# Four-batch transformer: channel attention, routed GELU feed-forward, rotary attention, ternary layer

A Trainium2 kernel in raw Bass, and a series of changes to it. Each change is traced through the code, then its result is given.

The kernel keeps four batches of `x` in SBUF and takes them through a context attention with two layer norms, a router and a GELU feed-forward, then a rotary attention, an output projection and a ternary layer. Most matrix operands are split into high and low `F32R` parts, and `three` lists three products per term, which `product` sums in PSUM. In the first phase each `a_iteration(j, more)` finishes batch `j` while it prepares the next batches; the tensor, scalar, vector and gpsimd engines each run their own copy of the loop. A layer norm numbered `n` passes from `bn_stats` and `bn_aggr` on the vector engine through `rstd_of(n)` on gpsimd to `ln_apply(n, ...)` on the scalar engine. Counting semaphores order everything: each normalisation adds 4 to `ln_stats`, `ln_agg` and `ln_xn` (which starts at 1) and 1 to `ln_rstd`.

## The inputs

The reference program's inputs, by name, type and shape:

~~~text
x: float32 [4, 512, 512]
ctx_1024: float32 [4, 512, 256]
fside_BxSx2_0: float32 [4, 512, 2]
L0_xattn_Wq: float32 [128, 256]
L0_xattn_bq: float32 [128]
L0_xattn_Wk: float32 [128, 256]
L0_xattn_bk: float32 [128]
L0_ffn_router_weight: float32 [512]
L0_ffn_router_bias: float32 [1]
L0_ffn_w1: float32 [512, 2048]
L0_ffn_b1: float32 [2048]
L0_ffn_w2: float32 [2048, 512]
L0_ffn_b2: float32 [512]
L1_xattn_Wq: float32 [512, 512]
L1_xattn_Wkv: float32 [256, 1024]
L1_xattn_Wout: float32 [512, 512]
L1_xattn_bout: float32 [512]
L1_ffn_weight: float32 [512, 512]
L1_ffn_bias: float32 [512]
~~~

## The kernel

This version passes the check below. Parts that the changes do not touch are left out, as marked.

~~~python
from contextlib import ExitStack
import concourse.bass as bass
import concourse.mybir as mybir
import numpy as np
F32 = mybir.dt.float32
F32R = mybir.dt.float32r
ACT = mybir.ActivationFunctionType
ALU = mybir.AluOpType
AX = mybir.AxisListType
P = 128
B, S, D = 4, 512, 512
C = 256
DQK = 128
DFF = 2048
H, HD = 32, 16
NT = S // P
KF = D // P
KC = C // P
FB = DFF // 512
W = 512
LN_EPS = 1e-5
TERNARY_EPS = 1e-10
ROPE_BASE = 10000.0
HALF = 4
QUADS = H // 4
PAIRS = 2
ROW_MAX = 48
RING = 4
NQ = B * QUADS
A_PER = 18
A_RING = 3
E_BANK = 4
def attention_step(s):
    order = []
    for slot in range(8):
        order.append(("M", s + 2, 2 * slot))
        if slot % 2 == 0:
            order.append(("S", s + 3, slot // 2))
        if slot == 1:
            order.append(("AV", s - 1, NT - 1))
        if slot in (3, 5, 7):
            order.append(("AV", s, slot // 2 - 1))
        order.append(("M", s + 2, 2 * slot + 1))
        order.append(("QK", s, slot))
        if slot == 2:
            order.append(("R", s + 1, 0))
        if slot == 4:
            order.append(("O", s - 1, 0))
    return [e for e in order if 0 <= e[1] < NQ]
V_NUMBER = {}
# ... lines 51 to 56 left out
C2_LOOPS = (NQ - 4) // C2_BODY
C2_TAIL = range(1 + C2_BODY * C2_LOOPS, NQ + 1)
V_PER = 18 * C2_BODY
def build(nc, t):
    with ExitStack() as ctx:
        def sb(name, shape, dt=F32, stack=ctx):
            return stack.enter_context(nc.sbuf_tensor(name, shape, dt))
        def sem(name):
            return ctx.enter_context(nc.semaphore(name))
        banks = ctx.enter_context(nc.psum_tensor("banks", [P, 8, W], F32))
        bank = [banks[:, i, :] for i in range(8)]
        x = sb("x", [P, B * NT, D])
        ident = sb("ident_sb", [P, P])
        b1 = sb("b1_sb", [P, DFF // P])
        rb = sb("rb_sb", [P, 1])
        minus_rb = sb("minus_rb", [P, 1])
        router = sb("router", [P, B * NT])
        mv = sb("mv", [P, NT, 2])
        stats = sb("stats", [P, 2, NT, 6])
        rstd = sb("rstd", [P, NT])
        minus_half = sb("minus_half", [P, NT])
        shift = sb("shift", [P, NT])
        small = sb("small", [P, 5 * NT])
        scl = sb("scl", [P, 4])
        cosd = sb("cosd", [P, B * NT, 2 * HALF, 2])
        sind = sb("sind", [P, B * NT, 2 * HALF, 2])
        ones = cosd[:].rearrange("p t f e -> p (t f e)")[:, 0:P]
        ab = ExitStack()
        x2h = sb("x2h", [P, B, KF, S], F32R, ab)
        x2l = sb("x2l", [P, B, KF, S], F32R, ab)
        ph_a = ExitStack()
        ct = sb("ct", [P, KC, S], F32, ph_a)
        cth = sb("cth", [P, KC, S], F32R, ph_a)
        ctl = sb("ctl", [P, KC, S], F32R, ph_a)
        qh, ql, kh, kl = (sb(n, [P, S], F32R, ph_a) for n in ("qh", "ql", "kh", "kl"))
        wqk = sb("wqk", [P, 2, KC, DQK], F32, ph_a)
        wqkh = sb("wqkh", [P, 2, KC, DQK], F32R, ph_a)
        wqkl = sb("wqkl", [P, 2, KC, DQK], F32R, ph_a)
        att = sb("att", [P, NT, S], F32, ph_a)
        xn1 = sb("xn1", [P, NT, D], F32, ph_a)
        sb("phase_a_pad", [P, 3, D], F32, ph_a)
        xn2 = sb("xn2", [P, NT, D], F32, ph_a)
# ... lines 99 to 169 left out
        ftl = sb("ftl", [P, KF, S], F32R)
        ld_const, ld_x, ld_ct = sem("ld_const"), sem("ld_x"), sem("ld_ct")
        tab, tab_sin = sem("tab"), sem("tab_sin")
        wqk_hi, wqk_lo = sem("wqk_hi"), sem("wqk_lo")
        ln_stats, ln_agg, ln_eps, ln_pow, ln_rstd, ln_xn = (
            sem("ln_" + n) for n in ("stats", "agg", "eps", "pow", "rstd", "xn"))
        ct_hi, ct_lo = sem("ct_hi"), sem("ct_lo")
# ... lines 177 to 199 left out
        def f32(ap):
            return ap.bitcast(F32)
        def r32(ap):
            return ap.bitcast(F32R)
        STARTED = tuple((s, 1) for s in (f1_gelu, f2_free, g_lo, g_hi, q_ready, rope_done, dt_lo, ln_xn)) + (
            (q_free, 4), (v_copied, 4))
        N_CONST = 10
        def wait_apart(eng, sem_, value):
            value = eng.to_reg(value)
            eng.wait_ge(ld_const, 16 * N_CONST)
            eng.wait_ge(sem_, value)
        def three(ah, al, bh, bl):
            return ((ah, bh), (ah, bl), (al, bh))
        A_HEAD = HI_HEAD = 12
        HI_PER = A_PER - NT
        def a_first(j):
            return A_HEAD + A_PER * j
        def hi_first(j):
            return HI_HEAD + HI_PER * j
        A_TAIL = a_first(B - 2) + A_PER - 2
        HI_TAIL = hi_first(B - 2) + HI_PER - 2
        A_ALL = A_TAIL + 2 * NT
        def xm_bank(i):
            return bank[E_BANK + 2 + i if i < 2 else i]
        def o_first(b):
            return 16 * b - 8
        def tile_of(b, i):
            return x[:, bass.ds(NT * b + i, 1), :].rearrange("p o n -> p (o n)")
        @block.sync
        def _(sp):
# ... lines 230 to 236 left out
            for b in range(B):
                if b:
                    sp.wait_ge(ct_lo, b)
                sp.dma_start(ct[:], t["ctx"][b].rearrange("(k p) n -> p k n", p=P)).then_inc(ld_ct, 16)
                sp.dma_start(x[:, NT * b:NT * (b + 1), :], t["x"][b].rearrange("(i p) d -> p i d", p=P)).then_inc(ld_x, 16)
                sp.wait_ge(ld_x, 16 * (b + 1))
            sp.wait_ge(a_free, a_first(B - 2) + 12)
            def wait_slot(n):
                if n >= 4:
                    sp.wait_ge(w_hi, 2 * (n - 3))
                    sp.wait_ge(w_lo, 2 * (n - 3))
# ... lines 248 to 265 left out
            def max_rows(it, q):
                sp.wait_ge(v_free, V_NUMBER["R", q, 0] + 1 + (V_PER * it if it is not None else 0))
                for pr in range(PAIRS):
                    for hp in range(2):
                        row = 4 * pr + 2 * hp
                        sp.dma_start(f32(qst[64 * hp + ROW_MAX:64 * hp + ROW_MAX + 2, q % RING, pr, :]),
                                     mrow[row:row + 2, q % 2, :]).then_inc(mx_dma, 16)
# ... lines 273 to 293 left out
            for b in range(B):
                sp.wait_ge(o_free, o_first(b + 1) + 16 if b < B - 1 else 16 * B)
                sp.dma_start(t["out"][b].rearrange("(i p) d -> p i d", p=P), x[:, b * NT:(b + 1) * NT, :]).then_inc(st_out, 16)
            sp.wait_ge(st_out, 16 * B)
        @block.tensor
        def _(pe):
            def transposes(dst_bank, src, rows=P):
                for i in range(NT):
                    last = pe.transpose(dst_bank[0:rows, i * P:(i + 1) * P], src(i), ident[:])
                return last
            def product(dst, terms):
                for n, (a_, b_) in enumerate(terms):
                    last = pe.matmul(dst, a_, b_, start=(n == 0), stop=(n == len(terms) - 1))
                return last
# ... lines 308 to 310 left out
            def a_freed(n):
                if not isinstance(n, int) or n > 0:
                    pe.wait_ge(a_free, n)
            def queries_keys(b, n0, n):
                pe.wait_ge(ct_hi, b + 1)
                pe.wait_ge(ct_lo, b + 1)
                if not isinstance(b, int) or b:
                    pe.wait_ge(e_exp, NT * b)
                for j in range(2):
                    product(bank[E_BANK + j], [m for k in range(KC) for m in three(
                        wqkh[:, j, k, :], wqkl[:, j, k, :], cth[:, k, :], ctl[:, k, :])]).then_inc(a_ready, 1)
            def energies(b, n, after=True):
                pe.wait_ge(a_free, n)
                for i in range(NT):
                    rows = slice(i * P, (i + 1) * P)
                    if after and i >= 2:
                        a_freed(n + 4 + i - 2 + 1)
                    product(bank[E_BANK + i], three(qh[:, rows], ql[:, rows], kh[:], kl[:])).then_inc(e_ready, 1)
            def transposed(src, ready, value, n0, n, before=NT):
                pe.wait_ge(ready, value)
                for k in range(KF):
                    a_freed(n0 + n + k - before + 1)
                    transposes(bank[k], lambda i: src[:, i, k * P:(k + 1) * P]).then_inc(a_ready, 1)
            def ln_att(b, n0, tiles):
                for i in tiles:
                    rows = slice(i * P, (i + 1) * P)
                    if i < 2:
                        pe.wait_ge(e_exp, NT * (b + 1))
                    else:
                        a_freed(n0 + i - NT + 1)
                    product(xm_bank(i), [m for k in range(NT) for m in three(
                        xth[:, k, rows], xtl[:, k, rows], atth[:, k, :], attl[:, k, :])]).then_inc(a_ready, 1)
            def a_iteration(j, more):
                n0 = a_first(j)
                pe.wait_ge(a_free, n0 - 6)
                ln_att(j, n0, (0, 1))
                energies(j + 1, n0 - 4)
                ln_att(j, n0, (2, 3))
                transposed(xn1, ln_xn, 1 + NT * (2 * j + 2), n0, 4)
                transposed(att, e_att, NT * (j + 2), n0, 8)
                if more:
                    queries_keys(j + 2, n0, 12)
                transposed(xn2, ln_xn, 1 + NT * (2 * j + 3), n0, *((14, 6) if more else (12, 4)))
# ... lines 354 to 361 left out
            a_iteration(B - 2, False)
            pe.wait_ge(a_free, A_TAIL - 4)
            ln_att(B - 1, A_TAIL, range(NT))
            transposed(xn2, ln_xn, 1 + NT * 2 * B, A_TAIL, 4)
            pe.wait_ge(a_free, A_ALL)
            pe.wait_ge(e_exp, NT * B)
            for fb in range(FB):
# ... lines 369 to 371 left out
                with pe.Fori(0, B) as b:
# ... lines 373 to 381 left out
                    for f in range(4):
                        pe.wait_ge(g_hi, 1 + 4 * it + f + 1)
                        pe.wait_ge(g_lo, 1 + 4 * it + f + 1)
                        for i in range(NT):
# ... lines 386 to 390 left out
                            if f == 3:
                                last.then_inc(f2_ready, 1)
            pe.wait_ge(f2_free, 1 + 4 * B * FB)
            pe.wait_ge(w_hi, 8 * (FB + 1))
            pe.wait_ge(w_lo, 8 * (FB + 1))
            with pe.Fori(0, B) as b:
                def keys_values(half, i):
                    rows = slice(i * P, (i + 1) * P)
                    cols = slice(half * D, (half + 1) * D)
                    product(bank[i], [m for k in range(KC) for m in three(
                        dth[:, k, rows], dtl[:, k, rows], wkvh[:, k, cols], wkvl[:, k, cols])]).then_inc(q_ready, 1)
# ... lines 402 to 418 left out
            def event(it, kind, q, n):
                def wait(sem_, first, per):
                    if it is not None:
                        pe.wait_ge(sem_, first + per * it)
                    elif first > 0:
                        pe.wait_ge(sem_, first)
                def v_bank():
                    number = V_NUMBER[kind, q, n]
                    wait(v_free, number - 1, V_PER)
                    return bank[6 + number % 2]
# ... lines 429 to 446 left out
                elif kind == "QK":
# ... lines 448 to 452 left out
                    for hp in range(2):
                        r = 64 * hp
                        last = pe.matmul(bank[2 * (gi % 2) + hp], kst[r:r + 64, ring, pr, kt * P:(kt + 1) * P],
                                         qst[r:r + 64, ring, pr, :], start=True, stop=True)
                    last.then_inc(lt_ready, 1)
                elif kind == "AV":
                    if n == 0:
# ... lines 460 to 462 left out
                    for h in range(4):
                        gi = 8 * q + 2 * n + h // 2
                        last = pe.matmul(bank[4][32 * h:32 * h + HD + 1, :], va[:, q % 2, n, h, :],
                                         wt[:, gi % 4, h % 2, :], start=(n == 0), stop=(n == NT - 1))
                    last.then_inc(av_done, 1)
                else:
                    wait(ot_done, q + 1, C2_BODY)
# ... lines 470 to 493 left out
            def transpose_att(b):
                pe.wait_ge(at_copy, b + 1)
                for k in range(KF):
                    transposes(bank[k], lambda i: atok[:, i, k * P:(k + 1) * P]).then_inc(o_ready, 1)
            def transpose_ln(b):
                pe.wait_ge(ln_xn, 1 + NT * (3 * B + b + 1))
                for k in range(KF):
                    transposes(bank[4 + k], lambda i: ftok[:, i, k * P:(k + 1) * P]).then_inc(o_ready, 1)
            def out_projection(freed):
                pe.wait_ge(o_free, freed)
                for i in range(NT):
                    rows = slice(i * P, (i + 1) * P)
                    product(bank[i], [m for k in range(KF) for m in three(
                        ath[:, k, rows], atl[:, k, rows], woh[:, k, :], wol[:, k, :])]).then_inc(o_ready, 1)
            def feed_forward(freed):
                pe.wait_ge(o_free, freed)
                for i in range(NT):
                    rows = slice(i * P, (i + 1) * P)
                    product(bank[4 + i], [m for k in range(KF) for m in (
                        (fth[:, k, rows], tern[:, k, :]), (ftl[:, k, rows], tern[:, k, :]))]).then_inc(o_ready, 1)
            transpose_att(0)
            out_projection(KF)
            with pe.Fori(1, B) as b:
                n0 = o_first(b)
                pe.wait_ge(ln_agg, NT * (3 * B + b))
                transpose_att(b)
                pe.wait_ge(o_free, n0)
# ... lines 521 to 527 left out
        def _(act):
            def ln_apply(n, b, dst):
                act.wait_ge(ln_rstd, n + 1)
                for i in range(NT):
                    act.activation(dst[:, i, :], tile_of(b, i), ACT.Identity, scale=rstd[:, i:i + 1],
                                   bias=shift[:, i:i + 1]).then_inc(ln_xn, 1)
            act.wait_ge(ld_const, 16 * N_CONST)
            act.activation(wqkh[:], wqk[:], ACT.Copy).then_inc(wqk_hi, 1)
            def split_ct(b):
                act.wait_ge(ld_ct, 16 * (b + 1))
                act.activation(cth[:], ct[:], ACT.Copy).then_inc(ct_hi, 1)
            def a_group(n0, n, b_):
                act.wait_ge(a_ready, n0 + n + 1)
                return bank[b_]
            def hi_qk(n0, n):
                for j, dst in enumerate((qh, kh)):
                    act.activation(dst[:], a_group(n0, n + j, E_BANK + j), ACT.Identity, bias=bqk[:, j:j + 1]).then_inc(a_hi, 1)
            def exps(b):
                for i in range(NT):
                    act.wait_ge(e_max, NT * b + i + 1)
                    act.activation(att[:, i, :], bank[E_BANK + i], ACT.Exp, bias=nmax[:, i:i + 1],
                                   accum_out=rsum[:, i:i + 1]).then_inc(e_exp, 1)
            def normalise(b):
                for i in range(NT):
                    act.wait_ge(e_rec, NT * b + i + 1)
                    act.activation(att[:, i, :], att[:, i, :], ACT.Copy, scale=small[:, 12 + i:13 + i]).then_inc(e_att, 1)
            def hi_x2(b, n0, n):
                hi_parts(lambda k: x2h[:, bass.ds(b, 1), k, :].rearrange("p o n -> p (o n)"), n0, n)
            def hi_parts(dst, n0, n):
                for k in range(KF):
                    act.activation(dst(k), a_group(n0, n + k, k), ACT.Copy).then_inc(a_hi, 1)
            def router_exp(b):
                act.wait_ge(rt_z, NT * (b + 1))
                act.activation(small[:, NT:2 * NT], small[:, 0:NT], ACT.Exp, scale=-1.0,
                               bias=minus_rb[:, 0:1]).then_inc(rt_exp, 1)
            act.wait_ge(tab, 8)
            for n, dst in ((0, cosd), (1, sind)):
                a_ = ang[:, n].rearrange("p t a f -> p t (a f)")
                act.activation(dst[:, :, :, 0], a_, ACT.Sin, scale=1.0 if n == 0 else -1.0).then_inc(tab_sin, 1)
                act.activation(dst[:, :, :, 1], a_, ACT.Sin).then_inc(tab_sin, 1)
            split_ct(0)
            ln_apply(0, 0, xn1)
            hi_qk(0, 0)
            split_ct(1)
            exps(0)
            hi_parts(lambda k: xth[:, k, :], 0, 2)
            normalise(0)
            hi_parts(lambda k: atth[:, k, :], 0, 6)
            hi_qk(0, 10)
            ln_apply(1, 1, xn1)
            def a_iteration(j, more):
                n0 = a_first(j)
                if more:
                    split_ct(j + 2)
                exps(j + 1)
                normalise(j + 1)
                hi_parts(lambda k: xth[:, k, :], n0, 4)
                ln_apply(2 * j + 2, j, xn2)
                hi_parts(lambda k: atth[:, k, :], n0, 8)
                if more:
                    hi_qk(n0, 12)
                hi_x2(j, n0, 14 if more else 12)
                router_exp(j)
                if more:
                    ln_apply(2 * j + 3, j + 2, xn1)
            with act.Fori(0, B - 2) as j:
                a_iteration(j, True)
            a_iteration(B - 2, False)
            ln_apply(2 * B - 1, B - 1, xn2)
            hi_x2(B - 1, A_TAIL, 4)
            router_exp(B - 1)
            act.wait_ge(a_free, A_ALL)
            for fb in range(FB):
                with act.Fori(0, B) as b:
                    it = b + fb * B
                    act.wait_ge(g_lo, 1 + 4 * it)
                    act.wait_ge(g_hi, 1 + 4 * it)
                    for f in range(4):
                        act.wait_ge(f1_ready, 4 * it + f + 1)
                        act.activation(g[:, f, :], bank[f], ACT.Gelu_apprx_tanh,
                                       bias=b1[:, 4 * fb + f:4 * fb + f + 1]).then_inc(f1_gelu, 1)
            act.wait_ge(f2_free, 1 + 4 * B * FB)
            def split_dt(b):
                act.wait_ge(dt_ld, 16 * (b + 1))
                act.activation(dth[:], dt_[:], ACT.Copy).then_inc(dt_hi, 1)
            def c1_batch(b, more):
                for k in range(KF):
                    act.wait_ge(q_ready, 1 + 16 * b + 4 + k + 1)
                    act.activation(yth[:, k, :], bank[4 + k], ACT.Copy).then_inc(q_hi, 1)
                for i in range(NT):
                    act.wait_ge(q_ready, 1 + 16 * b + 8 + i + 1)
                    act.activation(vr[:, bass.ds(QUADS * b, QUADS), i, :],
                                   bank[i].rearrange("p (q n) -> p q n", q=QUADS), ACT.Copy).then_inc(v_copied, 1)
                if more:
                    split_dt(b + 1)
                    ln_apply(2 * B + 1 + b, b + 1, tok)
            split_dt(0)
            ln_apply(2 * B, 0, tok)
            with act.Fori(0, B - 1) as b:
                c1_batch(b, True)
            c1_batch(B - 1, False)
            def event(it, kind, q, n):
                def wait(sem_, first, per):
                    if it is not None:
                        act.wait_ge(sem_, first + per * it)
                    elif first > 0:
                        act.wait_ge(sem_, first)
# ... lines 635 to 664 left out
            def copy_att(b):
                act.activation(atok[:].rearrange("p i (q n) -> p i q n", q=QUADS),
                               qr[:, bass.ds(QUADS * b, QUADS), :, :].rearrange("p q i n -> p i q n"),
                               ACT.Copy).then_inc(at_copy, 1)
            def hi_o(dst, n0, first_bank):
                for k in range(KF):
                    act.wait_ge(o_ready, n0 + k + 1)
                    act.activation(dst[:, k, :], bank[first_bank + k], ACT.Copy).then_inc(o_hi, 1)
            act.wait_ge(v_free, len(V_NUMBER))
            copy_att(0)
            hi_o(ath, 0, 0)
            copy_att(1)
            ln_apply(3 * B, 0, ftok)
            with act.Fori(1, B - 1) as b:
                hi_o(ath, o_first(b), 0)
                hi_o(fth, o_first(b) + 4, 4)
                copy_att(b + 1)
                ln_apply(3 * B + b, b, ftok)
            hi_o(ath, o_first(B - 1), 0)
            hi_o(fth, o_first(B - 1) + 4, 4)
            ln_apply(4 * B - 1, B - 1, ftok)
            hi_o(fth, 16 * B - 8, 4)
        @block.vector
        def _(dve):
            def ln_aggregate(n, slot=0):
                for i in range(NT):
                    if isinstance(n, int):
                        if n and i == 0:
                            dve.wait_ge(ln_rstd, n)
                        dve.wait_ge(ln_stats, NT * n + i + 1)
                    else:
                        if i == 0:
                            wait_apart(dve, ln_rstd, n)
                        wait_apart(dve, ln_stats, NT * n + i + 1)
                    dve.bn_aggr(mv[:, i, :], stats[:, slot, i, :]).then_inc(ln_agg, 1)
            def ln_tiles(b, slot):
                for i in range(NT):
                    dve.bn_stats(stats[:, slot, i, :], tile_of(b, i)).then_inc(ln_stats, 1)
            def ln_statistics(n, b, slot=0):
                ln_tiles(b, slot)
                ln_aggregate(n, slot)
            def low_parts(dst, dst_hi, h0, h):
                for k in range(KF):
                    dve.wait_ge(a_hi, h0 + h + k + 1)
                    dve.tensor_tensor(dst(k), bank[k], f32(dst_hi(k)), ALU.subtract).then_inc(a_free, 1)
            def low_qk(h0, h):
                for j, (dst, dst_hi) in enumerate(((ql, qh), (kl, kh))):
                    dve.wait_ge(a_hi, h0 + h + j + 1)
                    dve.scalar_tensor_tensor(dst[:], bank[E_BANK + j], bqk[:, j:j + 1], f32(dst_hi[:]),
                                             ALU.add, ALU.subtract).then_inc(a_free, 1)
            def maxima(b):
                for i in range(NT):
                    dve.wait_ge(e_ready, NT * b + i + 1)
                    dve.tensor_reduce(nmax[:, i:i + 1], bank[E_BANK + i], AX.X, ALU.max, negate=True).then_inc(e_max, 1)
            def reciprocals(b):
                for i in range(NT):
                    dve.wait_ge(e_exp, NT * b + i + 1)
                    dve.reciprocal(small[:, 12 + i:13 + i], rsum[:, i:i + 1]).then_inc(e_rec, 1)
            def add_att(b, n0, tiles):
                for i in tiles:
                    dve.wait_ge(a_ready, n0 + i + 1)
                    dve.tensor_tensor(tile_of(b, i), xm_bank(i), tile_of(b, i), ALU.add).then_inc(a_free, 1)
            def new_statistics(b, n0, tiles):
                for i in tiles:
                    if isinstance(b, int):
                        dve.wait_ge(a_free, n0 + i + 1)
                    else:
                        wait_apart(dve, a_free, n0 + i + 1)
                    dve.bn_stats(stats[:, 0, i, :], tile_of(b, i)).then_inc(ln_stats, 1)
            def router_scores(b):
                dve.wait_ge(ln_xn, 1 + NT * ((2 * B if isinstance(b, int) and b == B - 1 else 2 * b + 3)))
                for i in range(NT):
                    if i:
                        dve.wait_ge(rt_z, NT * b + i)
                    dve.tensor_tensor_reduce(scratch[:], xn2[:, i, :], rw[:], 1.0, 0.0, ALU.mult, ALU.add,
                                             small[:, i:i + 1]).then_inc(rt_z, 1)
            def router_weight(b):
                dve.wait_ge(rt_exp, b + 1)
                dve.tensor_scalar(small[:, 2 * NT:3 * NT], small[:, NT:2 * NT], 1.0, None, ALU.add).then_inc(rt_den, 1)
                dve.wait_ge(rt_den, b + 1)
                dve.reciprocal(router[:, bass.ds(NT * b, NT)], small[:, 2 * NT:3 * NT])
                dve.reciprocal(small[:, 4 * NT:5 * NT], small[:, 2 * NT:3 * NT]).then_inc(rt_w, 1)
            dve.wait_ge(ld_const, 16 * N_CONST)
            dve.tensor_scalar(minus_rb[:], rb[:], -1.0, None, ALU.mult)
            two_pi = 2 * np.pi
            c1 = 6.28125
            c2 = float(np.round((two_pi - c1) * 2.0 ** 20)) / 2.0 ** 20
# ... lines 752 to 762 left out
            dve.wait_ge(tab, 3)
            dve.tensor_scalar(turns[:], turns[:], magic, None, ALU.subtract).then_inc(tab, 1)
            for n, c in enumerate((c1, c2, c3)):
                dve.wait_ge(tab, 4 + n)
                dve.scalar_tensor_tensor(both, turns[:], -c, both, ALU.mult, ALU.add).then_inc(tab, 1)
            dve.wait_ge(tab, 7)
            dve.tensor_scalar(both, both, 3.1415925, -3.1415925, ALU.min, ALU.max).then_inc(tab, 1)
            def split_hi(fb, c):
                dve.wait_ge(w_ld, 32 * (4 * fb + c + 1))
                for j, dst in enumerate((w1h, w2h)):
                    dve.tensor_copy(dst[fb % 2][:, bass.ds(c, 1), :], wst[:, bass.ds(c, 1), j, :]).then_inc(w_hi, 1)
            dve.wait_ge(ld_x, 16)
            ln_statistics(0, 0)
            low_qk(0, 0)
            maxima(0)
            reciprocals(0)
            low_parts(lambda k: xtl[:, k, :], lambda k: xth[:, k, :], 0, 2)
            low_parts(lambda k: attl[:, k, :], lambda k: atth[:, k, :], 0, 6)
            dve.wait_ge(ld_x, 32)
            ln_statistics(1, 1, 1)
            low_qk(0, 10)
            def a_iteration(j, more):
                n0, h0 = a_first(j), hi_first(j)
                add_att(j, n0, (0, 1))
                maxima(j + 1)
                reciprocals(j + 1)
                new_statistics(j, n0, (0, 1))
                for i in (2, 3):
                    add_att(j, n0, (i,))
                    new_statistics(j, n0, (i,))
                ln_aggregate(2 * j + 2)
                if more:
                    wait_apart(dve, ld_x, 16 * (j + 3))
                    ln_tiles(j + 2, 1)
                low_parts(lambda k: xtl[:, k, :], lambda k: xth[:, k, :], h0, 0)
                low_parts(lambda k: attl[:, k, :], lambda k: atth[:, k, :], h0, 4)
                if more:
                    ln_aggregate(2 * j + 3, 1)
                    low_qk(h0, 8)
                h = 10 if more else 8
                x2_j = lambda m: (lambda k: m[:, bass.ds(j, 1), k, :].rearrange("p o n -> p (o n)"))
                router_scores(j)
                low_parts(x2_j(x2l), x2_j(x2h), h0, h)
                router_weight(j)
            with dve.Fori(0, B - 2) as j:
                a_iteration(j, True)
            a_iteration(B - 2, False)
            last = B - 1
            for i in range(NT):
                add_att(last, A_TAIL, (i,))
                new_statistics(last, A_TAIL, (i,))
            ln_aggregate(2 * B - 1)
            for c in range(4):
                split_hi(0, c)
            router_scores(last)
            low_parts(lambda k: x2l[:, last, k, :], lambda k: x2h[:, last, k, :], HI_TAIL, 0)
            router_weight(last)
            for fb in range(FB):
                with dve.Fori(0, B) as b:
                    it = b + fb * B
                    for f in range(4):
                        dve.wait_ge(f1_gelu, 1 + 4 * it + f + 1)
                        dve.tensor_copy(gh[:, f, :], g[:, f, :]).then_inc(g_hi, 1)
                    if fb:
                        dve.wait_ge(f2_ready, 4 * B * fb)
                    else:
                        dve.wait_ge(x_b2, NT * B)
                    split_hi(fb + 1, b)
                    for i in range(NT):
                        dve.wait_ge(f2_ready, 4 * it + i + 1)
                        dve.scalar_tensor_tensor(tile_of(b, i), bank[4 + i], router[:, bass.ds(NT * b + i, 1)],
                                                 tile_of(b, i), ALU.mult, ALU.add).then_inc(f2_free, 1)
            dve.wait_ge(f2_free, 1 + 4 * B * FB)
            dve.wait_ge(w_lo, 8 * (FB + 1))
            ln_statistics(2 * B, 0)
            def rotate(b, c0, bank0, dst, slot0):
                for i in range(NT):
# ... lines 840 to 850 left out
                    for e in range(2):
                        last = dve.tensor_tensor(r2[:, :, :, e], z2[:, :, :, 1 - e],
                                                 sin_i[:, :, :, e].to_broadcast([P, H, 2 * HALF]), ALU.mult)
                    last.then_inc(q_free, 1)
            def c1_batch(b, more):
                rotate(b, 0, 0, kr, 0)
                for k in range(KF):
                    dve.wait_ge(q_hi, KF * b + k + 1)
                    dve.tensor_tensor(ytl[:, k, :], bank[4 + k], f32(yth[:, k, :]), ALU.subtract).then_inc(q_free, 1)
                if more:
                    ln_statistics(2 * B + 1 + b, b + 1)
                rotate(b, 12, 4, qr, NT)
            with dve.Fori(0, B - 1) as b:
# ... lines 864 to 868 left out
            def event(it, kind, q, n):
                def wait(sem_, first, per):
                    if it is not None:
                        dve.wait_ge(sem_, first + per * it)
                    elif first > 0:
                        dve.wait_ge(sem_, first)
# ... lines 875 to 887 left out
                elif kind == "R":
                    dve.tensor_copy(mrow[:, q % 2, :], src[0:8, :]).then_inc(v_free, 1)
                else:
                    o = src.rearrange("p (i h r) -> p i h r", i=NT, h=4)
                    dve.reciprocal(rinv[:, q % 2], o[:, :, :, HD]).then_inc(o_rinv, 1)
                    wait(o_rinv, q + 1, C2_BODY)
                    dst = qr[:, q, :, :] if it is None else qr[:, bass.ds(q + C2_BODY * it, 1), :, :].rearrange(
                        "p o i n -> p (o i) n")
                    dve.tensor_tensor(dst.rearrange("p i (h d) -> p i h d", h=4), o[:, :, :, 0:HD],
# ... lines 897 to 927 left out
            def low_o(dst, dst_hi, h, first_bank):
                for k in range(KF):
                    dve.wait_ge(o_hi, h + k + 1)
                    dve.tensor_tensor(dst[:, k, :], bank[first_bank + k], f32(dst_hi[:, k, :]), ALU.subtract).then_inc(o_free, 1)
            def add_out(b, n):
                for i in range(NT):
                    dve.wait_ge(bo_done, NT * b + i + 1)
                    dve.wait_ge(o_ready, n + i + 1)
                    dve.tensor_tensor(tile_of(b, i), bank[i], tile_of(b, i), ALU.add).then_inc(o_free, 1)
            def normed(b, n):
                if isinstance(b, int):
                    dve.wait_ge(o_free, n)
                else:
                    wait_apart(dve, o_free, n)
                ln_statistics(3 * B + b, b)
            def add_ff(b, n):
                for i in range(NT):
                    dve.wait_ge(x_bias, NT * b + i + 1)
                    dve.wait_ge(o_ready, n + i + 1)
                    dve.scalar_tensor_tensor(tile_of(b, i), bank[4 + i], scl[:, 3:4], tile_of(b, i),
                                             ALU.mult, ALU.add).then_inc(o_free, 1)
            low_o(atl, ath, 0, 0)
# ... lines 950 to 961 left out
        def _(pool):
            def rstd_of(n):
                if isinstance(n, int):
                    pool.wait_ge(ln_agg, NT * (n + 1))
                    pool.wait_ge(ln_xn, 1 + NT * n)
                else:
                    wait_apart(pool, ln_agg, NT * (n + 1))
                    wait_apart(pool, ln_xn, 1 + NT * n)
                pool.tensor_scalar(shift[:], mv[:, :, 0], -1.0, 0.0, ALU.mult, ALU.add)
                pool.tensor_scalar(rstd[:], mv[:, :, 1], LN_EPS, 1.0, ALU.add, ALU.mult).then_inc(ln_eps, 1)
                pool.wait_ge(ln_eps, n + 1)
                pool.tensor_tensor(rstd[:], rstd[:], minus_half[:], ALU.pow).then_inc(ln_pow, 1)
                pool.wait_ge(ln_pow, n + 1)
                pool.tensor_tensor(shift[:], shift[:], rstd[:], ALU.mult).then_inc(ln_rstd, 1)
# ... lines 976 to 978 left out
            def split_ct(b):
                pool.wait_ge(ct_hi, b + 1)
                pool.tensor_tensor(ctl[:], ct[:], f32(cth[:]), ALU.subtract).then_inc(ct_lo, 1)
            def residual(b, n):
                for i in range(NT):
                    if isinstance(b, int):
                        pool.wait_ge(ln_xn, 1 + NT * n + i + 1)
                    else:
                        wait_apart(pool, ln_xn, 1 + NT * n + i + 1)
                    pool.tensor_tensor(tile_of(b, i), tile_of(b, i), xn2[:, i, :], ALU.add).then_inc(x_res, 1)
            def add_b2(b):
                for i in range(NT):
                    if i == 0:
                        wait_apart(pool, rt_w, b + 1)
                    if isinstance(b, int):
                        pool.wait_ge(x_res, NT * b + i + 1)
                    else:
                        wait_apart(pool, x_res, NT * b + i + 1)
                    pool.tensor_scalar(b2w[:, i % 2, :], b2[:], small[:, 4 * NT + i:4 * NT + i + 1], 0.0,
                                       ALU.mult, ALU.add).then_inc(b2_w, 1)
                    if isinstance(b, int):
                        pool.wait_ge(b2_w, NT * b + i + 1)
                    else:
                        wait_apart(pool, b2_w, NT * b + i + 1)
                    pool.tensor_tensor(tile_of(b, i), tile_of(b, i), b2w[:, i % 2, :], ALU.add).then_inc(x_b2, 1)
            split_ct(0)
            rstd_of(0)
            split_ct(1)
            rstd_of(1)
            def a_iteration(j, more):
                if more:
                    split_ct(j + 2)
                rstd_of(2 * j + 2)
                if more:
                    rstd_of(2 * j + 3)
                residual(j, 2 * j + 2)
                add_b2(j)
            with pool.Fori(0, B - 2) as j:
                a_iteration(j, True)
            a_iteration(B - 2, False)
            rstd_of(2 * B - 1)
            def split_lo(fb, c):
                if isinstance(c, int):
                    pool.wait_ge(w_hi, 2 * (4 * fb + c + 1))
                else:
                    wait_apart(pool, w_hi, 2 * (4 * fb + c + 1))
                for j, (dst, hi_) in enumerate(((w1l, w1h), (w2l, w2h))):
                    pool.tensor_tensor(dst[fb % 2][:, bass.ds(c, 1), :], wst[:, bass.ds(c, 1), j, :],
                                       f32(hi_[fb % 2][:, bass.ds(c, 1), :]), ALU.subtract).then_inc(w_lo, 1)
            for c in range(4):
                split_lo(0, c)
            residual(B - 1, 2 * B - 1)
            add_b2(B - 1)
# ... lines 1032 to 1038 left out
            pool.wait_ge(f2_free, 1 + 4 * B * FB)
            rstd_of(2 * B)
            def add_rotated(b, c0, dst, slot0):
                for i in range(NT):
                    n = slot0 + i
                    d = dst[:, bass.ds(QUADS * b, QUADS), i, :]
                    if isinstance(b, int):
                        pool.wait_ge(q_free, 4 + 12 * b + c0 + i + 1)
                    else:
                        wait_apart(pool, q_free, 4 + 12 * b + c0 + i + 1)
                    pool.tensor_tensor(d, d, rbuf[:, n % 2, :].rearrange("p (q n) -> p q n", q=QUADS),
                                       ALU.add).then_inc(rope_done, 1)
            def split_dt(b):
                pool.wait_ge(dt_hi, b + 1)
                pool.tensor_tensor(dtl[:], dt_[:], f32(dth[:]), ALU.subtract).then_inc(dt_lo, 1)
            def c1_batch(b, more):
                add_rotated(b, 0, kr, 0)
                if more:
                    rstd_of(2 * B + 1 + b)
                    split_dt(b + 1)
                add_rotated(b, 8, qr, NT)
# ... lines 1060 to 1069 left out
            for par in range(2):
                pool.memset(stg[:, par, 0, :, :, ROW_MAX:64], 0.0)
                pool.memset(stg[:, par, 1, :, :, ROW_MAX:ROW_MAX + 2], 1.0)
                last = pool.memset(stg[:, par, 1, :, :, ROW_MAX + 2:64], 0.0)
            last.then_inc(stg_zero, 1)
            def stage(it, q):
                def wait(sem_, first, per):
                    if it is not None:
                        wait_apart(pool, sem_, first + per * it)
                    elif first > 0:
                        pool.wait_ge(sem_, first)
                def quad(m):
                    return m[:, q, :, :] if it is None else m[:, bass.ds(q + C2_BODY * it, 1), :, :].rearrange(
                        "p o i n -> p (o i) n")
                wait(s_ready, 4 * (q - 1), 4 * C2_BODY)
                for what, src, lo_at, hi_at in ((0, qr, 1, 2), (1, kr, 2, 1)):
# ... lines 1086 to 1089 left out
                    pool.tensor_copy(sv[:, :, :, hi_at, :], sv[:, :, :, 0, :])
                    last = pool.tensor_tensor(sv[:, :, :, lo_at, :], src_q, sv[:, :, :, 0, :], ALU.subtract)
                last.then_inc(stg_done, 1)
            def values(it, q):
                if it is not None:
                    wait_apart(pool, av_done, 4 * (q - 1) + 4 * C2_BODY * it)
                elif q >= 2:
                    pool.wait_ge(av_done, 4 * (q - 1))
                src = vr[:, q, :, :] if it is None else vr[:, bass.ds(q + C2_BODY * it, 1), :, :].rearrange(
                    "p o i n -> p (o i) n")
                pool.tensor_copy(va[:, q % 2, :, :, 0:HD], src.rearrange("p i (h d) -> p i h d", h=4)).then_inc(va_done, 1)
# ... lines 1101 to 1114 left out
            def add_bout(b):
                for i in range(NT):
                    pool.tensor_tensor(tile_of(b, i), tile_of(b, i), boutb[:], ALU.add).then_inc(bo_done, 1)
            def add_bias(b):
                for i in range(NT):
                    if isinstance(b, int):
                        pool.wait_ge(ln_xn, 1 + NT * (3 * B + b) + i + 1)
                    else:
                        wait_apart(pool, ln_xn, 1 + NT * (3 * B + b) + i + 1)
                    pool.tensor_tensor(tile_of(b, i), tile_of(b, i), biasb[:], ALU.add).then_inc(x_bias, 1)
            pool.wait_ge(v_free, len(V_NUMBER))
            pool.wait_ge(ld_cb, 32)
# ... lines 1127 to 1135 left out
    def over(a):
        return c(np_.broadcast_to(a.reshape(1, -1), (P, a.size)))
# ... lines 1138 to 1159 left out
def kernel(**inputs):
    import concourse.bacc as bacc
    from concourse.bass_utils import run_bass_kernel_spmd
    arrays = layouts(np, {k: np.asarray(v) for k, v in inputs.items()})
    nc = bacc.Bacc("TRN2", target_bir_lowering=False, num_devices=1)
    t = {k: nc.dram_tensor("in_" + k, a.shape, mybir.dt.from_np(a.dtype), kind="ExternalInput").ap() for k, a in arrays.items()}
    t["out"] = nc.dram_tensor("out", (B, S, D), F32, kind="ExternalOutput").ap()
    build(nc, t)
    arrays = {"in_" + k: a for k, a in arrays.items()}
    return run_bass_kernel_spmd(nc, [arrays], core_ids=[0]).results[0]["out"]
~~~

## The check

Each version is built for the chip and then run in the instruction-level simulator with its race detector on. The run must end, and the outputs must be finite and agree with the reference within bounds. A version can fail by a data race (a PSUM bank conflict among them), a semaphore race, a deadlock, NaN or inf, wrong values, a read of memory that it has not written, or a refusal by the build. The simulator fills memory that was never written with NaN and refuses most reads of bytes that still belong to an earlier tile.

## Change 1, to the kernel above

~~~diff
--- before.py
+++ after.py
@@ -72,7 +72,7 @@
         minus_rb = sb("minus_rb", [P, 1])
         router = sb("router", [P, B * NT])
         mv = sb("mv", [P, NT, 2])
-        stats = sb("stats", [P, 2, NT, 6])
+        stats = sb("stats", [P, NT, 6])
         rstd = sb("rstd", [P, NT])
         minus_half = sb("minus_half", [P, NT])
         shift = sb("shift", [P, NT])
@@ -573,8 +573,8 @@
             hi_parts(lambda k: xth[:, k, :], 0, 2)
             normalise(0)
             hi_parts(lambda k: atth[:, k, :], 0, 6)
+            ln_apply(1, 1, xn1)
             hi_qk(0, 10)
-            ln_apply(1, 1, xn1)
             def a_iteration(j, more):
                 n0 = a_first(j)
                 if more:
@@ -587,9 +587,9 @@
                 if more:
                     hi_qk(n0, 12)
                 hi_x2(j, n0, 14 if more else 12)
-                router_exp(j)
                 if more:
                     ln_apply(2 * j + 3, j + 2, xn1)
+                router_exp(j)
             with act.Fori(0, B - 2) as j:
                 a_iteration(j, True)
             a_iteration(B - 2, False)
@@ -686,7 +686,7 @@
             hi_o(fth, 16 * B - 8, 4)
         @block.vector
         def _(dve):
-            def ln_aggregate(n, slot=0):
+            def ln_aggregate(n):
                 for i in range(NT):
                     if isinstance(n, int):
                         if n and i == 0:
@@ -696,13 +696,11 @@
                         if i == 0:
                             wait_apart(dve, ln_rstd, n)
                         wait_apart(dve, ln_stats, NT * n + i + 1)
-                    dve.bn_aggr(mv[:, i, :], stats[:, slot, i, :]).then_inc(ln_agg, 1)
-            def ln_tiles(b, slot):
-                for i in range(NT):
-                    dve.bn_stats(stats[:, slot, i, :], tile_of(b, i)).then_inc(ln_stats, 1)
-            def ln_statistics(n, b, slot=0):
-                ln_tiles(b, slot)
-                ln_aggregate(n, slot)
+                    dve.bn_aggr(mv[:, i, :], stats[:, i, :]).then_inc(ln_agg, 1)
+            def ln_statistics(n, b):
+                for i in range(NT):
+                    dve.bn_stats(stats[:, i, :], tile_of(b, i)).then_inc(ln_stats, 1)
+                ln_aggregate(n)
             def low_parts(dst, dst_hi, h0, h):
                 for k in range(KF):
                     dve.wait_ge(a_hi, h0 + h + k + 1)
@@ -724,13 +722,12 @@
                 for i in tiles:
                     dve.wait_ge(a_ready, n0 + i + 1)
                     dve.tensor_tensor(tile_of(b, i), xm_bank(i), tile_of(b, i), ALU.add).then_inc(a_free, 1)
-            def new_statistics(b, n0, tiles):
                 for i in tiles:
                     if isinstance(b, int):
                         dve.wait_ge(a_free, n0 + i + 1)
                     else:
                         wait_apart(dve, a_free, n0 + i + 1)
-                    dve.bn_stats(stats[:, 0, i, :], tile_of(b, i)).then_inc(ln_stats, 1)
+                    dve.bn_stats(stats[:, i, :], tile_of(b, i)).then_inc(ln_stats, 1)
             def router_scores(b):
                 dve.wait_ge(ln_xn, 1 + NT * ((2 * B if isinstance(b, int) and b == B - 1 else 2 * b + 3)))
                 for i in range(NT):
@@ -779,29 +776,27 @@
             low_parts(lambda k: xtl[:, k, :], lambda k: xth[:, k, :], 0, 2)
             low_parts(lambda k: attl[:, k, :], lambda k: atth[:, k, :], 0, 6)
             dve.wait_ge(ld_x, 32)
-            ln_statistics(1, 1, 1)
+            ln_statistics(1, 1)
             low_qk(0, 10)
             def a_iteration(j, more):
                 n0, h0 = a_first(j), hi_first(j)
+                n_ln = 2 * j + 2
                 add_att(j, n0, (0, 1))
                 maxima(j + 1)
+                add_att(j, n0, (2,))
                 reciprocals(j + 1)
-                new_statistics(j, n0, (0, 1))
-                for i in (2, 3):
-                    add_att(j, n0, (i,))
-                    new_statistics(j, n0, (i,))
-                ln_aggregate(2 * j + 2)
-                if more:
-                    wait_apart(dve, ld_x, 16 * (j + 3))
-                    ln_tiles(j + 2, 1)
+                add_att(j, n0, (3,))
+                ln_aggregate(n_ln)
                 low_parts(lambda k: xtl[:, k, :], lambda k: xth[:, k, :], h0, 0)
                 low_parts(lambda k: attl[:, k, :], lambda k: atth[:, k, :], h0, 4)
                 if more:
-                    ln_aggregate(2 * j + 3, 1)
                     low_qk(h0, 8)
                 h = 10 if more else 8
                 x2_j = lambda m: (lambda k: m[:, bass.ds(j, 1), k, :].rearrange("p o n -> p (o n)"))
                 router_scores(j)
+                if more:
+                    wait_apart(dve, ld_x, 16 * (j + 3))
+                    ln_statistics(2 * j + 3, j + 2)
                 low_parts(x2_j(x2l), x2_j(x2h), h0, h)
                 router_weight(j)
             with dve.Fori(0, B - 2) as j:
@@ -810,7 +805,6 @@
             last = B - 1
             for i in range(NT):
                 add_att(last, A_TAIL, (i,))
-                new_statistics(last, A_TAIL, (i,))
             ln_aggregate(2 * B - 1)
             for c in range(4):
                 split_hi(0, c)
~~~

The change gives `stats` one slot instead of two, folds the `bn_stats` calls into `add_att`, runs `ln_statistics(2 * j + 3, j + 2)` after `router_scores`, and reorders `ln_apply` against `hi_qk` and `router_exp`. Two things are to be checked: whether each `bn_aggr` reads `stats` before later `bn_stats` overwrite it, and whether the waits around `ln_apply(2 * j + 3, j + 2, xn1)` form no cycle.

`rstd_of(n)` waits `ln_agg` at 4(n + 1), so `ln_rstd` reaches n + 1 only after the four `bn_aggr` of n. Each rewriting `bn_stats` stands behind a vector wait that carries this. For n = 0, `low_qk(0, 0)` needs `hi_qk(0, 0)`, which follows `ln_apply(0, 0, xn1)`. For n = 1, `low_qk(0, 10)` needs `hi_qk(0, 10)`, now behind `ln_apply(1, 1, xn1)`. For 2j + 2, `router_scores(j)` waits `ln_xn` at 8j + 13. For 2j + 3, `router_weight(j)` waits `rt_exp`, and `router_exp(j)` sits behind `ln_apply(2 * j + 3, j + 2, xn1)`. One slot therefore suffices.

That `ln_apply` waits `ln_rstd` at 2j + 4. `rstd_of(2 * j + 3)` needs `ln_xn` at 8j + 13, from a call the scalar engine issued earlier, and `ln_agg` at 8j + 16 from `ln_statistics(2 * j + 3, j + 2)`. Ahead of those statistics the vector engine needs `hi_qk(n0, 12)`, the same `ln_xn`, and `ld_x` at 16(j + 3), whose DMA follows `ct_lo` at j + 2. The vector engine awaits `router_exp(j)` only afterwards, in `router_weight(j)`, so no circle closes.

Verdict: it passes the check.

Result: the version passed the check.

## Change 2, to the kernel above

~~~diff
--- before.py
+++ after.py
@@ -574,12 +574,12 @@
             normalise(0)
             hi_parts(lambda k: atth[:, k, :], 0, 6)
             hi_qk(0, 10)
-            ln_apply(1, 1, xn1)
             def a_iteration(j, more):
                 n0 = a_first(j)
                 if more:
                     split_ct(j + 2)
                 exps(j + 1)
+                ln_apply(2 * j + 1, j + 1, xn1)
                 normalise(j + 1)
                 hi_parts(lambda k: xth[:, k, :], n0, 4)
                 ln_apply(2 * j + 2, j, xn2)
@@ -588,8 +588,6 @@
                     hi_qk(n0, 12)
                 hi_x2(j, n0, 14 if more else 12)
                 router_exp(j)
-                if more:
-                    ln_apply(2 * j + 3, j + 2, xn1)
             with act.Fori(0, B - 2) as j:
                 a_iteration(j, True)
             a_iteration(B - 2, False)
@@ -697,11 +695,9 @@
                             wait_apart(dve, ln_rstd, n)
                         wait_apart(dve, ln_stats, NT * n + i + 1)
                     dve.bn_aggr(mv[:, i, :], stats[:, slot, i, :]).then_inc(ln_agg, 1)
-            def ln_tiles(b, slot):
+            def ln_statistics(n, b, slot=0):
                 for i in range(NT):
                     dve.bn_stats(stats[:, slot, i, :], tile_of(b, i)).then_inc(ln_stats, 1)
-            def ln_statistics(n, b, slot=0):
-                ln_tiles(b, slot)
                 ln_aggregate(n, slot)
             def low_parts(dst, dst_hi, h0, h):
                 for k in range(KF):
@@ -778,26 +774,26 @@
             reciprocals(0)
             low_parts(lambda k: xtl[:, k, :], lambda k: xth[:, k, :], 0, 2)
             low_parts(lambda k: attl[:, k, :], lambda k: atth[:, k, :], 0, 6)
-            dve.wait_ge(ld_x, 32)
-            ln_statistics(1, 1, 1)
             low_qk(0, 10)
             def a_iteration(j, more):
                 n0, h0 = a_first(j), hi_first(j)
+                n_ln = 2 * j + 2
                 add_att(j, n0, (0, 1))
                 maxima(j + 1)
+                if isinstance(j, int):
+                    dve.wait_ge(ld_x, 16 * (j + 2))
+                else:
+                    wait_apart(dve, ld_x, 16 * (j + 2))
+                ln_statistics(2 * j + 1, j + 1, 1)
                 reciprocals(j + 1)
                 new_statistics(j, n0, (0, 1))
                 for i in (2, 3):
                     add_att(j, n0, (i,))
                     new_statistics(j, n0, (i,))
-                ln_aggregate(2 * j + 2)
-                if more:
-                    wait_apart(dve, ld_x, 16 * (j + 3))
-                    ln_tiles(j + 2, 1)
+                ln_aggregate(n_ln)
                 low_parts(lambda k: xtl[:, k, :], lambda k: xth[:, k, :], h0, 0)
                 low_parts(lambda k: attl[:, k, :], lambda k: atth[:, k, :], h0, 4)
                 if more:
-                    ln_aggregate(2 * j + 3, 1)
                     low_qk(h0, 8)
                 h = 10 if more else 8
                 x2_j = lambda m: (lambda k: m[:, bass.ds(j, 1), k, :].rearrange("p o n -> p (o n)"))
@@ -1004,13 +1000,11 @@
             split_ct(0)
             rstd_of(0)
             split_ct(1)
-            rstd_of(1)
             def a_iteration(j, more):
+                rstd_of(2 * j + 1)
                 if more:
                     split_ct(j + 2)
                 rstd_of(2 * j + 2)
-                if more:
-                    rstd_of(2 * j + 3)
                 residual(j, 2 * j + 2)
                 add_b2(j)
             with pool.Fori(0, B - 2) as j:
~~~

The change moves the statistics, `rstd_of` and `ln_apply` of normalisation `2 * j + 1` from the prologue and the previous iteration into iteration `j`. Two things are to be checked: whether the three engines still take the normalisations in one order, matching the counts on `ln_agg`, `ln_rstd` and `ln_xn`, and whether `reciprocals(j + 1)` and `normalise(j + 1)` stay reachable behind the added waits.

In iteration `j` the vector engine aggregates 2j + 1 and then 2j + 2, gpsimd runs `rstd_of(2 * j + 1)` and then `rstd_of(2 * j + 2)`, and the scalar engine applies them in that order. With 0 in the prologues and 7 in the tails, j = 0, 1, 2 covers 1 to 6. On entry `ln_stats` and `ln_agg` stand at 8j + 4, `ln_xn` at 8j + 5, `ln_rstd` at 2j + 1. Normalisation 2j + 1 waits `ln_stats` at 8j + 5 to 8j + 8, `ln_agg` at 8j + 8 and `ln_rstd` at 2j + 2, each supplied by its own steps. `transposed(xn1, ...)` waits `ln_xn` at 8j + 9, the end of that `ln_apply`.

The scalar engine meets the added wait after `exps(j + 1)`, which needs `maxima(j + 1)`, ahead of the moved statistics. Those need `ld_x` at 16(j + 2) and `ln_rstd` at 2j + 1, both obtainable before this `ln_apply`. `rstd_of(2 * j + 1)` follows `add_b2(j - 1)`, whose `rt_w` the vector engine has already given. `reciprocals(j + 1)` then needs only `e_exp`, and `normalise(j + 1)` only `e_rec`, so both are reached.

Verdict: it passes the check.

Result: the version passed the check.

## Change 3, on top of change 2

~~~diff
--- before.py
+++ after.py
@@ -1000,11 +1000,13 @@
             split_ct(0)
             rstd_of(0)
             split_ct(1)
+            rstd_of(1)
             def a_iteration(j, more):
-                rstd_of(2 * j + 1)
                 if more:
                     split_ct(j + 2)
                 rstd_of(2 * j + 2)
+                if more:
+                    rstd_of(2 * j + 3)
                 residual(j, 2 * j + 2)
                 add_b2(j)
             with pool.Fori(0, B - 2) as j:
~~~

The change puts `rstd_of(1)` back in the gpsimd prologue and `rstd_of(2 * j + 3)` back before `residual(j, 2 * j + 2)`, leaving the other engines' order alone. Two things are to be checked: whether the `ln_agg` count `rstd_of(2 * j + 3)` awaits is reachable without `residual` and `add_b2` of iteration `j`, and whether `residual` reads `xn2` before `ln_apply(2 * j + 4, j + 1, xn2)` overwrites it.

`rstd_of(2 * j + 3)` waits `ln_agg` at 8j + 16, which `ln_statistics(2 * j + 1, j + 1, 1)` supplies in vector iteration j + 1. On the way there the vector engine waits `a_hi`, `ln_xn` and `rt_exp` from the scalar engine, `a_ready` from `ln_att` of batch j + 1, `e_ready` from `energies` of batch j + 2, `ld_x` at 16(j + 3), and `ln_rstd` at 2j + 3. Those energies need `ct_lo` at j + 3, and gpsimd issues `split_ct(j + 2)` ahead of both `rstd_of` calls. `ln_rstd` at 2j + 3 comes from `rstd_of(2 * j + 2)`, directly in front. `residual` and `add_b2` raise `x_res`, `b2_w` and `x_b2`, none of them in that list, so the count arrives with both still pending.

`residual(j, 2 * j + 2)` reads `xn2` and raises `x_res`; `add_b2(j)` waits `x_res` at 4j + 1 to 4j + 4, so all four reads have finished before gpsimd leaves iteration `j`. `rstd_of(2 * j + 4)` is issued afterwards, and `ln_apply(2 * j + 4, j + 1, xn2)` waits `ln_rstd` at 2j + 5. For batch 2 the same waits precede `rstd_of(2 * B - 1)`. The overwrite follows the reads.

Verdict: it passes the check.

Result: the version passed the check.

## Change 4, on top of change 2

~~~diff
--- before.py
+++ after.py
@@ -774,6 +774,8 @@
             reciprocals(0)
             low_parts(lambda k: xtl[:, k, :], lambda k: xth[:, k, :], 0, 2)
             low_parts(lambda k: attl[:, k, :], lambda k: atth[:, k, :], 0, 6)
+            dve.wait_ge(ld_x, 32)
+            ln_statistics(1, 1, 1)
             low_qk(0, 10)
             def a_iteration(j, more):
                 n0, h0 = a_first(j), hi_first(j)
~~~

The change adds a wait on `ld_x` and `ln_statistics(1, 1, 1)` to the vector prologue, before iterations that each call `ln_statistics(2 * j + 1, j + 1, 1)`. Two things are to be checked: whether the `ln_stats` and `ln_agg` counts still identify the normalisation each waiter means, and whether `mv` is not rewritten by `bn_aggr` while `rstd_of` reads it.

`ln_statistics(0, 0)` brings `ln_stats` and `ln_agg` to 4, and the added call brings both to 8. Iteration 0 runs normalisation 1 again: four `bn_stats` rewrite slot 1 and raise `ln_stats` from 8 to 12, but `ln_aggregate` waits only 5 to 8, which the prologue has supplied. `bn_aggr` of tile 0 therefore reads `stats[:, slot, i, :]` with no wait on the `bn_stats` just issued. The Trainium skill, page "VectorE: DVE Perf Modes", says that AWS's compiler treats a same-engine read-after-write as needing a semaphore. This is a race on `stats`. In iteration 1 the waits 13 to 16 are likewise already met while slot 1 still holds batch 1.

For `mv`, the repeated `bn_aggr` is guarded by `ln_rstd` at 1, which `rstd_of(0)` gives. The prologue's `ln_agg` of 8 has already released `rstd_of(1)` to read `mv`, and its `ln_rstd` of 2 is not awaited. That is a second fault in the same instruction, which reads its `stats` operand before it writes `mv`, so the first is met first.

Verdict: it fails with a data race.

Result: the version failed with a data race.

~~~text
RaceCondition: Single-core race (core 0)
READ(stats) without proper synchronization with prior op WRITE(stats) which is DVE instruction #55, but this READ is only synchronized with DVE instructions through #50.
Prior Instruction I-4353 : DVE BNStats out=[dt.float32@stats_set+24:[[48, 128], [1, 6]]] in=[dt.float32@x_set:R[DVE_tmp_4358][[8192, 128], [1, 512]]]  update:S[ln_stats]++1
Current Instruction I-4393 : DVE BNStatsAggregate wait:S[ln_stats]>=R[DVE_tmp_4389] out=[dt.float32@mv_set:[[8, 128], [1, 2]]] in=[dt.float32@stats_set+24:[[48, 128], [1, 6]]]  update:S[ln_agg]++1
~~~

## Change 5, on top of change 1

~~~diff
--- before.py
+++ after.py
@@ -587,9 +587,9 @@
                 if more:
                     hi_qk(n0, 12)
                 hi_x2(j, n0, 14 if more else 12)
+                router_exp(j)
                 if more:
                     ln_apply(2 * j + 3, j + 2, xn1)
-                router_exp(j)
             with act.Fori(0, B - 2) as j:
                 a_iteration(j, True)
             a_iteration(B - 2, False)
@@ -686,7 +686,7 @@
             hi_o(fth, 16 * B - 8, 4)
         @block.vector
         def _(dve):
-            def ln_aggregate(n):
+            def ln_aggregate(n, slot=0):
                 for i in range(NT):
                     if isinstance(n, int):
                         if n and i == 0:
~~~

The change moves `router_exp(j)` ahead of `ln_apply(2 * j + 3, j + 2, xn1)` on the scalar engine and adds a `slot=0` parameter to `ln_aggregate`. Two things are to be checked: whether the `rt_z` count `router_exp(j)` awaits is reachable before that `ln_apply` runs, and whether `ln_aggregate` indexes the single-slot `stats` correctly at every call with the new parameter.

`router_exp(j)` waits `rt_z` at 4(j + 1), raised by `router_scores(j)`. Those scores wait `ln_xn` at 8j + 13, the end of `ln_apply(2 * j + 2, j, xn2)`, and follow `low_qk(h0, 8)`, which needs `hi_qk(n0, 12)`. The scalar engine issues both ahead of `router_exp(j)`, and on the vector engine the scores precede `ln_statistics(2 * j + 3, j + 2)`. `rt_z` is therefore reached with `ln_apply(2 * j + 3, j + 2, xn1)` still to come.

`stats` is `[P, NT, 6]`, and the body reads `stats[:, i, :]`; the calls `ln_aggregate(n)`, `ln_aggregate(n_ln)` and `ln_aggregate(2 * B - 1)` pass one argument, so `slot` selects nothing. The single slot must still survive from `bn_aggr` of 2j + 3 to the `bn_stats` in the next `add_att`, and `rt_exp` now precedes that `ln_apply`. Between them `router_weight(j)` issues a `tensor_scalar` that raises `rt_den` and waits `rt_den` at j + 1. The Trainium skill, page "PSUM — Partial Sum Buffer", calls the VectorE queue strict FIFO, so the earlier `bn_aggr` reads lie behind that increment. The slot is rewritten after they are done.

Verdict: it passes the check.

Result: the version passed the check.
